# A change to a kernel

A Trainium2 kernel in Tile. Each change is traced through the code before it is run; then its result is given, and at the end why.

## The inputs

From the reference program:

~~~python
kernel_name = 'mk_gnn_resnorm_d4_gnn_r8_47b7a5'
~~~

The reference program's inputs, by name, type and shape:

~~~text
x: float32 [12500, 64]
src: int32 [412500]
dst: int32 [412500]
edge_attr_32: float32 [412500, 32]
edge_type_64: int32 [412500]
edge_weight1: float32 [412500, 1]
L0_gnn_basis: float32 [64, 64, 64]
L0_gnn_comp: float32 [64, 64]
L0_gnn_bias: float32 [64]
L0_gnn_res_w: float32 [64, 64]
L0_gnn_res_b: float32 [64]
L0_gnn_gamma: float32 [64]
L0_gnn_beta: float32 [64]
L1_gnn_W1: float32 [64, 128]
L1_gnn_b1: float32 [128]
L1_gnn_W2: float32 [128, 64]
L1_gnn_b2: float32 [64]
L2_gnn_mW1: float32 [160, 128]
L2_gnn_mb1: float32 [128]
L2_gnn_mW2: float32 [128, 64]
L2_gnn_mb2: float32 [64]
L2_gnn_uW1: float32 [128, 128]
L2_gnn_ub1: float32 [128]
L2_gnn_uW2: float32 [128, 64]
L2_gnn_ub2: float32 [64]
~~~

## The kernel

This version passes the check below. Parts that the changes do not touch are left out, as marked.

~~~python
from contextlib import ExitStack
import numpy as np
import concourse.bacc as bacc
import concourse.bass as bass
import concourse.tile as tile
from concourse import mybir
from concourse.bass_utils import run_bass_kernel_spmd
from concourse.masks import make_identity
F32 = mybir.dt.float32
F16 = mybir.dt.float16
BF16 = mybir.dt.bfloat16
I32 = mybir.dt.int32
F8 = mybir.dt.float8e4
AF = mybir.ActivationFunctionType
OP = mybir.AluOpType
AX = mybir.AxisListType
PSUM = bass.MemoryType.PSUM
DRAM = bass.MemoryType.DRAM
EPS = 1e-5
D = 64
R = 64
H = 128
DE = 32
BK = 125
CT = 28
UT = 14
RW = 643
GQ = 5
SB = 4
XS = 4096.0
BIG = 1 << 20
class Dims:
    def __init__(self, N, E):
        self.N, self.E = N, E
        self.NB = N // BK
        self.T = -(-E // 128)
        self.EP = self.T * 128
        self.NCH = -(-self.T // CT)
        self.TP = self.NCH * CT
        self.NR = -(-E // RW)
        self.KLR = max(self.EP, self.NR * RW) + 256
        self.GPB = BK // GQ
        self.NG = self.NB * self.GPB
        assert N % BK == 0 and self.NB % 4 == 0
    def tiles(self, c):
        return min(CT, self.T - c * CT)
FIRST = (
# ... lines 48 to 51 left out
WEIGHTS = (
# ... lines 53 to 71 left out
def pack(inp, spec):
    cols = []
    for _, w, rows in spec:
        c = np.zeros((128, w), np.float32)
        for r, v in rows(inp).items():
            c[r : r + v.shape[0]] = v
        cols.append(c)
    return np.concatenate(cols, axis=1)
def host_layout(inp, N, E):
    d = Dims(N, E)
    def pad(a, n, v):
        out = np.full((n,) + a.shape[1:], v, a.dtype)
        out[: a.shape[0]] = a
        return out
    def chunked(a, v):
        a = pad(a, d.EP, v)
        cols = []
        for c in range(d.NCH):
            n = d.tiles(c)
            s = c * CT * 128
            cols.append(a[s : s + n * 128].reshape(128, n))
        return pad(np.concatenate(cols, axis=1).T, d.TP, v).T
    src, dst = inp["src"], inp["dst"]
    ety = inp["edge_type_64"]
    w = inp["edge_weight1"].reshape(-1)
    attr = pad(inp["edge_attr_32"], d.EP, 0)
    dstp = pad(dst, d.EP, BIG)
    djp = np.full((d.NCH, CT * 128), BIG, dst.dtype)
    ajp = np.zeros((d.NCH, DE, CT * 128), attr.dtype)
    for c in range(d.NCH):
        n = d.tiles(c)
        s = c * CT * 128
# ... lines 104 to 131 left out
    )
    return {k: np.ascontiguousarray(v) for k, v in a.items()}
class Gnn:
    def __init__(self, tc, N, E, ap, out, ctx, stop=None):
        self.tc, self.nc, self.d, self.ap, self.out = tc, tc.nc, Dims(N, E), ap, out
        self.ctx = ctx
        self.cp = ctx.enter_context(tc.tile_pool(name="cp", bufs=1))
        self.dr = ctx.enter_context(tc.tile_pool(name="dr", bufs=1, space=DRAM))
    def setup(self):
        nc, d, cp, dr, ap = self.nc, self.d, self.cp, self.dr, self.ap
        def const(name, shape, dt=F32):
            return cp.tile(shape, dt, name=name)
        self.ident = const("ident", [128, 128])
        make_identity(nc, self.ident)
        self.II = const("II", [128, D])
        nc.vector.tensor_add(self.II, self.ident[:, 0:D], self.ident[:, D:128])
        self.II2 = const("II2", [128, 2 * D])
        nc.vector.tensor_copy(self.II2[:, 0:D], self.II)
        nc.vector.tensor_copy(self.II2[:, D : 2 * D], self.II)
        self.iota = const("iota", [128, 128])
        nc.gpsimd.iota(
            self.iota, pattern=[[1, 128]], base=0, channel_multiplier=0,
            allow_small_or_imprecise_dtypes=True,
        )
        self.iota16 = const("iota16", [128, 512], F16)
        nc.gpsimd.iota(
            self.iota16, pattern=[[1, 512]], base=0, channel_multiplier=0,
            allow_small_or_imprecise_dtypes=True,
        )
        self.iotap = const("iotap", [128, 1])
        nc.gpsimd.iota(
            self.iotap, pattern=[[1, 1]], base=0, channel_multiplier=1,
            allow_small_or_imprecise_dtypes=True,
        )
        self.ones = const("ones", [128, 128])
        nc.vector.memset(self.ones, 1.0)
        self.ident8 = const("ident8", [128, 128], F8)
        nc.vector.tensor_copy(self.ident8, self.ident, saturate=False)
        self.m15 = const("m15", [128, 1])
        nc.vector.memset(self.m15, -15.0)
        def unpack(name, spec, eng):
            t = const(name, [128, sum(w for _, w, _ in spec)])
            eng.dma_start(t, ap[name])
            o = 0
            for n, w, _ in spec:
                setattr(self, n, t[:, o : o + w])
                o += w
        unpack("first", FIRST, nc.sync)
        unpack("weights", WEIGHTS, nc.scalar)
        self.compT, self.rw2 = self.compT[:D], self.rw2[:D]
        self.bias, self.mW2T, self.mb2, self.uW1b = (
            t[:D] for t in (self.bias, self.mW2T, self.mb2, self.uW1b)
        )
        self.Wc, self.uW1a = self.Wc[:DE], self.uW1a[: D + 1]
        self.Wm = const("Wm", [H, H])
        self.Wab = const("Wab", [D, 2 * H])
        nc.gpsimd.tensor_copy(self.Wab[:, 0:H], self.Wa[:D])
        nc.gpsimd.tensor_copy(self.Wab[:, H : 2 * H], self.Wb[:D])
        base_bi = const("base_bi", [128, d.NCH], I32)
        nc.scalar.dma_start(base_bi, ap["base"])
        self.base_bi, self.base_i = base_bi, base_bi[0:1, :]
        self.bp = const("bp", [128, d.NCH])
        nc.vector.tensor_scalar(self.bp, base_bi, self.iotap[:, 0:1], None, op0=OP.add)
        self.dl = const("dl", [128, d.TP])
        self.badcol = const("badcol", [128, 20])
        nc.vector.memset(self.badcol, 0.0)
        self.bad = const("bad", [1, 1], I32)
        self.deg = const("deg", [BK, d.NB])
        self.dinv = const("dinv", [BK, d.NB])
        self.din2 = const("din2", [BK, d.NB])
        self.dout2 = const("dout2", [BK, d.NB])
        self.cflag = const("cflag", [128, d.NB, GQ])
        self.rp5 = const("rp5", [1, d.NG], I32)
        self.zt = dr.tile([d.N * R, D], F32, name="zt")
        self.KL = dr.tile([d.KLR, 2], F32, name="KL")
        self.rpd = dr.tile([1, d.N + 128], F32, name="rpd")
        self.rp5d = dr.tile([1, d.NG], I32, name="rp5d")
        self.degd = dr.tile([1, d.N], F32, name="degd")
        self.Cd = [
            dr.tile([BK, SB, d.NB * BK], F8, name=f"Cd{b}") for b in range(d.NB // SB)
        ]
        self.dinvd = dr.tile([1, d.N], F32, name="dinvd")
        self.Pd = dr.tile([d.N, H], F32, name="Pd")
        self.Qd = dr.tile([d.N + 128, H], F32, name="Qd")
        self.x2Td = dr.tile([D, d.N], F32, name="x2Td")
        self.x2d = dr.tile([BK, d.NB * D], F32, name="x2d")
    def prep(self, pp, pool, rowp):
        nc, d, ap = self.nc, self.d, self.ap
        NB = d.NB
        rfi = pool.tile([BK, d.NR], I32, name="rfi")
        nc.scalar.dma_start(rfi, ap["rf"][0:1, :].to_broadcast([BK, d.NR]))
        rff = pool.tile([BK, d.NR], F32, name="rff")
        nc.vector.tensor_copy(rff, rfi)
        nval = pool.tile([BK, NB], F32, name="nval")
# ... lines 226 to 229 left out
        m = pool.tile([BK, NB], F32, name="m")
        scr = pool.tile([BK, max(RW, d.NR)], BF16, name="scr")
        for b in range(NB):
            nc.vector.tensor_scalar(
                scr[:, : d.NR], rff, nval[:, b : b + 1], None, op0=OP.is_lt, op1=OP.add,
                accum_out=m[:, b : b + 1],
            )
            if b % 4 == 3:
                yield
        ridx = pool.tile([BK, NB], I32, name="ridx")
        nc.vector.tensor_scalar(ridx, m, 1.0, 0.0, op0=OP.subtract, op1=OP.max)
        cnt = pool.tile([BK, NB], F32, name="cnt")
        for b in range(NB):
            rif = rowp.tile([BK, RW], F32, name="rif", bufs=3)
# ... lines 244 to 247 left out
            nc.vector.tensor_scalar(
                scr[:, :RW], rif, nval[:, b : b + 1], None, op0=OP.is_lt, op1=OP.add,
                accum_out=cnt[:, b : b + 1],
            )
            if b % 4 == 3:
                yield
        rp = pool.tile([BK, NB], F32, name="rp")
        nc.vector.scalar_tensor_tensor(rp, ridx, float(RW), cnt, op0=OP.mult, op1=OP.add)
        pt = pp.tile([128, 128], F32, name="pt")
        nc.tensor.matmul(pt[:NB, :BK], rp, self.ident[:BK, :BK], start=True, stop=True)
        rpT = pool.tile([NB, BK], F32, name="rpT")
        nc.vector.tensor_copy(rpT, pt[:NB, :BK])
        rpTi = pool.tile([NB, d.GPB], I32, name="rpTi")
        nc.vector.tensor_copy(rpTi, rpT[:, 0::GQ])
        nc.sync.dma_start(self.rp5d.rearrange("o (b g) -> (o b) g", g=d.GPB), rpTi)
        nc.sync.dma_start(self.rp5, self.rp5d)
        nc.sync.dma_start(self.rpd[:, 0 : d.N].rearrange("o (b p) -> (o b) p", p=BK), rpT)
        ce = pool.tile([1, 128], F32, name="ce")
        nc.vector.memset(ce, float(d.E))
        nc.sync.dma_start(self.rpd[:, d.N :], ce)
        rpn = pool.tile([NB, BK], F32, name="rpn")
        nc.sync.dma_start(rpn, self.rpd[:, 1 : d.N + 1].rearrange("o (b p) -> (o b) p", p=BK))
        gs = pool.tile([NB, d.GPB], F32, name="gs")
        nc.vector.tensor_sub(gs, rpn[:, GQ - 1 :: GQ], rpT[:, 0::GQ])
        degT = pool.tile([NB, BK], F32, name="degT")
        nc.vector.tensor_sub(degT, rpn, rpT)
# ... lines 274 to 276 left out
        nc.vector.tensor_scalar(gs, gs, 256.0, None, op0=OP.is_gt)
        nc.vector.tensor_reduce(self.badcol[:NB, 0:1], gs, axis=AX.X, op=OP.max)
        bn = pool.tile([1, d.NCH], I32, name="bn")
        nc.scalar.dma_start(bn, ap["basex"])
        bdf = pool.tile([1, d.NCH], F32, name="bdf")
        nc.vector.tensor_sub(bdf, bn, self.base_i)
        nc.vector.tensor_scalar(bdf, bdf, 127.0, None, op0=OP.is_gt)
        nc.vector.tensor_reduce(self.badcol[0:1, 1:2], bdf, axis=AX.X, op=OP.max)
    def flag(self, pp, pool):
        nc = self.nc
        nc.vector.tensor_reduce(self.badcol[:, 2:3], self.cflag.rearrange("p b i -> p (b i)"), axis=AX.X, op=OP.max)
        bc = pool.tile([128, 1], F32, name="bc")
        nc.vector.tensor_reduce(bc, self.badcol, axis=AX.X, op=OP.max)
        nc.vector.tensor_scalar(bc, bc, 1.0, None, op0=OP.min)
        pt = pp.tile([128, 128], F32, name="pt")
        nc.tensor.matmul(pt[:1, :1], bc, self.ones[:, 0:1], start=True, stop=True)
        nc.vector.tensor_scalar(self.bad, pt[:1, :1], 1.0, None, op0=OP.min)
    def beside_table(self, pp, pool, rowp):
        nc, d, ap = self.nc, self.d, self.ap
# ... lines 296 to 298 left out
        for t0 in range(0, d.TP, q):
            t1 = min(d.TP, t0 + q)
            n = t1 - t0
            sl = slice(t0, t1)
            nc.scalar.dma_start(self.w_t[:, sl], ap["w_t"][:, sl])
            s = rowp.tile([128, q], I32, name="es")
            e = rowp.tile([128, q], I32, name="ee")
            t = rowp.tile([128, q], I32, name="ed")
# ... lines 307 to 320 left out
    def make_dinv(self, pool, pp, degT):
        nc, NB = self.nc, self.d.NB
        nc.sync.dma_start(self.degd.rearrange("o (b p) -> (o b) p", p=BK), degT)
        pt = pp.tile([128, 128], F32, name="pt")
        nc.tensor.matmul(pt[:BK, :NB], degT, self.ident[:NB, :NB], start=True, stop=True)
        nc.vector.tensor_copy(self.deg, pt[:BK, :NB])
        dgT = pool.tile([NB, BK], F32, name="dgT")
        nc.vector.tensor_scalar(dgT, degT, 1.0, 1.0, op0=OP.add, op1=OP.max)
        nc.scalar.activation(dgT, dgT, AF.Sqrt)
        nc.vector.reciprocal(dgT, dgT)
        nc.sync.dma_start(self.dinvd.rearrange("o (b p) -> (o b) p", p=BK), dgT)
        dg = pool.tile([BK, NB], F32, name="dg")
        nc.vector.tensor_scalar(dg, self.deg, 1.0, 1.0, op0=OP.add, op1=OP.max)
        nc.scalar.activation(dg, dg, AF.Sqrt)
        nc.vector.reciprocal(self.dinv, dg)
        mx = pool.tile([BK, 2], F32, name="mx")
        nc.vector.tensor_reduce(mx[:, 0:1], dg, axis=AX.X, op=OP.max)
        nc.vector.tensor_reduce(mx[:, 1:2], self.dinv, axis=AX.X, op=OP.max)
        pt = pp.tile([128, 128], F32, name="pt")
        nc.tensor.matmul(pt[:2, :BK], mx, self.ident[:BK, :BK], start=True, stop=True)
        mr = pool.tile([2, 1], F32, name="mr")
        nc.vector.tensor_reduce(mr, pt[:2, :BK], axis=AX.X, op=OP.max)
        mb = pool.tile([2, 128], F32, name="mb")
        nc.vector.tensor_copy(mb, mr[:, 0:1].to_broadcast([2, 128]))
        sq = pool.tile([128, H], F32, name="sq")
        fr = pool.tile([128, 3], F32, name="fr")
# ... lines 347 to 352 left out
        pt = pp.tile([128, 128], F32, name="pt")
        nc.tensor.matmul(pt[:, 0:3], self.ones, fr, start=True, stop=True)
        nc.tensor.matmul(pt[:, 4:6], mb, self.ident[:2, :2], start=True, stop=True)
        b = pool.tile([128, 6], F32, name="bnd")
        nc.scalar.activation(b[:, 0:3], pt[:, 0:3], AF.Sqrt)
        nc.vector.tensor_copy(b[:, 4:6], pt[:, 4:6])
        t = pool.tile([128, 1], F32, name="bt")
# ... lines 360 to 363 left out
        nc.vector.tensor_scalar(t, t, b[:, 1:2], b[:, 5:6], op0=OP.mult, op1=OP.mult)
        nc.vector.tensor_scalar(t, t, 2.0**-14, 1e-30, op0=OP.mult, op1=OP.max)
        r = pool.tile([128, 1], F32, name="br")
        nc.vector.reciprocal(r, t)
        nc.vector.tensor_scalar(self.din2, self.dinv, r[:BK, :], None, op0=OP.mult)
        nc.vector.tensor_scalar(self.dout2, self.dinv, t[:BK, :], None, op0=OP.mult)
    def keys(self, pool):
# ... lines 371 to 373 left out
        for i in range(-(-d.T // q)):
            a, b = i * q, min(d.T, (i + 1) * q)
            n = b - a
            s = pool.tile([128, q], I32, name="ks", bufs=1)
            nc.scalar.dma_start(s[:, :n], ap["src_n"][:, a:b])
            t = pool.tile([128, q], I32, name="kd", bufs=1)
            nc.scalar.dma_start(t[:, :n], ap["dst_n"][:, a:b])
            u = pool.tile([128, q], I32, name="kx", bufs=1)
            nc.scalar.dma_start(u[:, :n], ap["dstx_n"][:, a:b])
            hi = pool.tile([128, q], I32, name="khi", bufs=1)
# ... lines 384 to 386 left out
            kl = pool.tile([128, q, 2], F32, name="kkl", bufs=1)
# ... lines 388 to 394 left out
            f = pool.tile([128, q], F32, name="kf", bufs=1)
            nc.vector.tensor_tensor(f[:, :n], t[:, :n], u[:, :n], op=OP.is_gt)
            nc.vector.tensor_reduce(self.badcol[:, 3 + i : 4 + i], f[:, :n], axis=AX.X, op=OP.max)
            yield
        npad = d.KLR - d.EP
        pw = -(-npad // 128)
        kp = pool.tile([128, pw, 2], F32, name="kp", bufs=1)
        nc.vector.memset(kp, float(1 << 22))
        full = npad // pw
        nc.scalar.dma_start(
            self.KL[d.EP : d.EP + full * pw, :].rearrange("(p t) v -> p t v", t=pw), kp[:full]
        )
        rest = npad - full * pw
        if rest:
            nc.scalar.dma_start(
                self.KL[d.EP + full * pw :, :].rearrange("(p t) v -> p t v", t=rest), kp[:1, :rest]
            )
    def rel_weights(self, pool, zp, pp):
        nc, d, ap = self.nc, self.d, self.ap
        M1 = self.M1 = pool.tile([2 * D, R, D], BF16, name="M1")
        M3 = self.M3 = pool.tile([2 * D, R, D], BF16, name="M3w")
        lo, up = slice(0, D), slice(D, 2 * D)
        for q in range(8):
            bas = zp.tile([R, 8, 2 * D], F32, name="bas")
            (nc.sync if q % 2 else nc.scalar).dma_start(
                bas.rearrange("b o i -> b (o i)"), self.ap["basis"][:, 1024 * q : 1024 * q + 1024]
            )
            ps = pp.tile([128, 1024], F32, name="zps2")
# ... lines 423 to 426 left out
            w1 = zp.tile([2 * D, 8, R], BF16, name="w1")
# ... lines 428 to 430 left out
            r = zp.tile([2 * D, 8, R], F32, name="wr")
            nc.vector.tensor_tensor(r, pv, w1, op=OP.subtract)
            w2 = zp.tile([2 * D, 8, R], BF16, name="w2")
# ... lines 434 to 436 left out
    def rel_table(self, zp, zb_, pp, beside):
# ... lines 438 to 441 left out
        for g in range(-(-d.N // 512)):
            n0, n1 = 512 * g, min(d.N, 512 * g + 512)
            w = n1 - n0
            xg = zp.tile([2 * D, 512], F32, name="xg")
# ... lines 446 to 448 left out
            x1 = zp.tile([2 * D, 512], BF16, name="zx1")
            nc.scalar.activation(x1[:, :w], xg[:, :w], AF.Copy)
            x3 = zp.tile([2 * D, 512], BF16, name="zx3")
            nc.gpsimd.tensor_copy(x3[lo, :w], x1[lo, :w])
            nc.vector.tensor_tensor(xg[:, :w], xg[:, :w], x1[:, :w], op=OP.subtract)
            x2 = zp.tile([2 * D, 512], BF16, name="zx2")
            nc.scalar.activation(x2[:, :w], xg[:, :w], AF.Copy)
            nc.vector.tensor_tensor(x3[up, :w], xg[up, :w], x2[up, :w], op=OP.subtract)
            for k in range(-(-w // 128)):
                a, b = 128 * k, min(w, 128 * k + 128)
                zb = zb_.tile([128, R * D], F32, name="zb")
                for q in range(4):
                    ps = pp.tile([128, 1024], F32, name="zps2")
# ... lines 462 to 469 left out
                    if q % 2:
                        nc.vector.tensor_copy(o, ps[: b - a, :])
                    else:
                        nc.scalar.activation(o, ps[: b - a, :], AF.Copy)
                nc.sync.dma_start(ztn[n0 + a : n0 + b, :], zb[: b - a, :])
# ... lines 475 to 477 left out
    def residual(self, pp, xg, n0, n1):
        nc = self.nc
        ps = pp.tile([128, 1024], F32, name="zps2")
        nc.tensor.matmul(ps[:, : n1 - n0], self.rw2, xg[:, : n1 - n0], start=True, stop=True)
        nc.scalar.activation(
            self.agg[D:128, n0:n1], ps[D:128, : n1 - n0], AF.Relu, bias=self.resb[D:128, :]
        )
    def layer0(self, jp, gp, sp, kp, cpool, pl, pc):
        nc, d, ap = self.nc, self.d, self.ap
        idx, w = self.idx0, self.w_t
        groups = list(range(d.NG))
        state = {}
        def check():
            if state.get("check"):
                Cf, b, i = state["check"].pop(0)
                n = d.NB * d.GPB
                nc.sync.dma_start(
                    self.Cd[b // SB][:, b % SB, i * n : (i + 1) * n], Cf[:BK, i * n : (i + 1) * n]
                )
                junk = jp.tile([128, n], F8, name="junk")
                nc.scalar.activation(
                    junk, Cf[:, i * n : (i + 1) * n], AF.Relu, bias=self.m15,
                    accum_out=self.cflag[:, b, i : i + 1], saturate=False,
                )
        def count_group(g):
            b, k = divmod(g, d.GPB)
            if k % 4 == 1:
                check()
            if k == 0:
                state["C"] = cpool.tile([128, d.NB, BK], F8, name="C")
            C = state["C"]
            off = nc.sync.value_load(self.rp5[0:1, g : g + 1], min_val=0, max_val=d.KLR - 256)
            t = kp.tile([128, 2, 2], F32, name="kt", bufs=24)
            nc.sync.dma_start(t, self.KL[bass.ds(off, 256), :].rearrange("(p j) v -> p j v", j=2))
            ps = pc.tile([128, GQ * d.NB], F32, name="cps")
            for j in range(2):
                hm = kp.tile([128, GQ * d.NB], BF16, name="hm")
                nc.vector.tensor_scalar(
                    hm, self.iota16[:, : GQ * d.NB], t[:, j, 0:1], float(-GQ * g * d.NB),
                    op0=OP.subtract, op1=OP.is_equal,
                )
                lm = kp.tile([128, 128], BF16, name="lm")
                nc.vector.tensor_scalar(
                    lm, self.iota16[:, :128], t[:, j, 1:2], None, op0=OP.is_equal
                )
                nc.tensor.matmul(ps, lm, hm, start=(j == 0), stop=(j == 1))
            nc.scalar.activation(
                C[:, :, GQ * k : GQ * k + GQ].rearrange("p h d -> p d h"),
                ps.rearrange("p (d h) -> p d h", h=d.NB), AF.Copy, saturate=False,
            )
            if k == d.GPB - 1:
                nc.vector.tensor_tensor(
                    C[:BK, b, :], C[:BK, b, :], self.ident8[:BK, :BK], op=OP.add, saturate=False
                )
                Cf = C.rearrange("p h d -> p (h d)")
                state["check"] = [(Cf, b, i) for i in range(GQ)]
        per = -(-d.NG // max(1, d.NCH - 2))
        for c in range(d.NCH):
            n, t0 = d.tiles(c), c * CT
            G = gp.tile([128, CT, D], F32, name="G")
            for j in range(n):
                nc.gpsimd.indirect_dma_start(
                    out=G[:, j, :], out_offset=None, in_=self.zt,
                    in_offset=bass.IndirectOffsetOnAxis(ap=idx[:, t0 + j : t0 + j + 1], axis=0),
                )
            ps = pl.tile([D, 128], F32, name="aps")
            for u0 in range(0, n, UT):
                m = min(UT, n - u0)
                sl = slice(t0 + u0, t0 + u0 + m)
                S = sp.tile([128, UT, 128], F32, name="S")
                nc.vector.tensor_tensor(
                    S[:, :m, :], self.dl[:, sl].unsqueeze(2).to_broadcast([128, m, 128]),
                    self.iota[:, None, :128].to_broadcast([128, m, 128]), op=OP.is_equal,
                )
                nc.vector.tensor_tensor(
                    G[:, u0 : u0 + m, :], G[:, u0 : u0 + m, :],
                    w[:, sl].unsqueeze(2).to_broadcast([128, m, D]), op=OP.mult,
                )
                for j in range(m):
                    nc.tensor.matmul(
                        ps, G[:, u0 + j, :], S[:, j, :],
                        start=(u0 + j == 0), stop=(u0 + j == n - 1),
                    )
            for g in groups[:per]:
                count_group(g)
            groups = groups[per:]
            off = nc.vector.value_load(self.base_i[0:1, c : c + 1], min_val=0, max_val=d.N - 1)
            a = self.agg[0:D, bass.ds(off, 128)]
            nc.vector.tensor_add(a, a, ps)
        for g in groups:
            count_group(g)
        while state["check"]:
            check()
    def norm(self, pool, y, out, n, tag=""):
        nc = self.nc
        s = pool.tile([BK, n], F32, name="lns" + tag)
        nc.vector.tensor_reduce(s, y, axis=AX.X, op=OP.add)
        nc.vector.tensor_scalar(s, s, 1.0 / D, None, op0=OP.mult)
        nc.vector.tensor_tensor(y, y, s.unsqueeze(2).to_broadcast([BK, n, D]), op=OP.subtract)
        q = pool.tile([BK, n, D], F32, name="lnq" + tag)
        nc.scalar.activation(q, y, AF.Square)
        v = pool.tile([BK, n], F32, name="lnv" + tag)
        nc.vector.tensor_reduce(v, q, axis=AX.X, op=OP.add)
        nc.vector.tensor_scalar(v, v, 1.0 / D, EPS, op0=OP.mult, op1=OP.add)
        nc.scalar.activation(v, v, AF.Sqrt)
        nc.vector.reciprocal(v, v)
        nc.vector.tensor_tensor(out, y, v.unsqueeze(2).to_broadcast([BK, n, D]), op=OP.mult)
    def split2(self, y, dst):
        nc = self.nc
        nc.scalar.activation(dst[:, :, 0:D], y, AF.Copy)
        nc.vector.tensor_tensor(dst[:, :, D : 2 * D], y, dst[:, :, 0:D], op=OP.subtract)
    def finish0(self, pool, wp, pp, pst, table=None):
        nc, d, ap = self.nc, self.d, self.ap
        NB, A, x1 = d.NB, self.agg, self.x1
        NS, W = NB // SB, SB * BK
        nc.scalar.dma_start(x1, ap["x_nb"].rearrange("p (b f) -> p b f", f=D))
        st = pool.tile([128, NS, 6], F32, name="st")
        for s in range(NS):
            sl = slice(s * W, s * W + W)
            nc.scalar.activation(A[0:D, sl], A[0:D, sl], AF.Relu, bias=self.bias)
            ps = pp.tile([128, 512], F32, name="yps")
            nc.tensor.matmul(ps[:, :W], self.II2, A[:, sl], start=True, stop=True)
            nc.vector.bn_stats(st[:, s, :], ps[:, :W])
        mv = pool.tile([128, 2], F32, name="mv0")
        nc.vector.bn_aggr(mv, st)
        rs = pool.tile([128, 1], F32, name="rs0")
# ... lines 604 to 607 left out
        sh = pool.tile([128, 1], F32, name="sh0")
        nc.vector.tensor_tensor(sh, mv[:, 0:1], rs, op=OP.mult)
        nc.vector.tensor_tensor(sh, self.beta, sh, op=OP.subtract)
        dg = pool.tile([128, D], F32, name="dg2")
        nc.vector.tensor_scalar(dg, self.II, rs[:, 0:1], None, op0=OP.mult)
        ps = pst.tile([1, D], F32, name="shp")
        nc.tensor.matmul(ps, sh[:D], self.ident[:D, :D], start=True, stop=True)
        sr = pool.tile([1, D], F32, name="shr")
        nc.vector.tensor_copy(sr, ps)
        dx = pool.tile([BK, NB], F32, name="dx")
        nc.vector.tensor_scalar(dx, self.dinv, XS if table is None else 1.0, None, op0=OP.mult)
        for p0 in range(0, NS, 5):
            p1 = min(NS, p0 + 5)
            n, sl = SB * (p1 - p0), slice(SB * p0, SB * p1)
            y = wp.tile([BK, 5 * SB, D], F32, name="y")
            for s in range(p0, p1):
                ps = pp.tile([128, 512], F32, name="yps")
                pv = ps[:BK, : SB * D].rearrange("p (k f) -> p k f", f=D)
                for k in range(SB):
                    b = SB * s + k
                    nc.tensor.matmul(
                        pv[:, k, :], A[:, BK * b : BK * b + BK], dg, start=True, stop=False
                    )
                    nc.tensor.matmul(pv[:, k, :], self.ones[0:1, :BK], sr, start=False, stop=True)
                nc.vector.tensor_tensor(
                    y[:, SB * (s - p0) : SB * (s - p0) + SB, :], pv,
# ... lines 634 to 640 left out
            if table is None:
                self.split2(y[:, :n, :], self.X2[:, sl, :])
            else:
                nc.sync.dma_start(table.rearrange("(b p) f -> p b f", p=BK)[:, sl, :], y[:, :n, :])
            nc.gpsimd.tensor_tensor(
                xx, xx, self.b2[:BK, None, :].to_broadcast([BK, n, D]), op=OP.add
            )
    def spread(self, src2, cin, pm, epilogue):
        nc, d = self.nc, self.d
        NB, HB, W = d.NB, d.NB // 4, SB * BK
        todo = []
        for s in range(NB // SB):
            ps = pm.tile([128, 512], F32, name="mps")
            marks = {(i + 1) * NB // (len(todo) + 1): f for i, f in enumerate(todo)}
            for half in range(4):
                C = cin.tile([BK, SB, HB, BK], F8, name="Cin")
                nc.sync.dma_start(
                    C.rearrange("p s h d -> p s (h d)"),
                    self.Cd[s][:, :, half * HB * BK : (half + 1) * HB * BK],
                )
                for h in range(HB):
# ... lines 662 to 667 left out
                    )
            todo = epilogue(s, ps[:, :W])
        for f in todo:
            f()
    def first_conv(self, s, ps, pool, pe):
        nc, W = self.nc, SB * BK
        dv = pool.tile([128, W], F32, name="dv")
        nc.scalar.dma_start(dv, self.dinvd[0:1, s * W : s * W + W].to_broadcast([128, W]))
        t = pool.tile([128, W], F32, name="t1")
        nc.vector.scalar_tensor_tensor(t, ps, 1.0 / XS, dv, op0=OP.mult, op1=OP.mult)
        return self.hidden(s, t, pool, pe)
    def hidden(self, s, t, pool, pe, table=None):
        nc, W = self.nc, SB * BK
        K, st = t.shape[0], {}
        def f1():
            ps = pe.tile([128, 512], F32, name="eps")
            nc.tensor.matmul(ps[:, :W], self.W1[:K], t, start=True, stop=True)
            h1 = pool.tile([H, W], F32, name="h1")
            nc.scalar.activation(h1, ps[:, :W], AF.Relu, bias=self.b1)
            st["h1"] = h1
        def f2():
            ps = pe.tile([128, 512], F32, name="eps")
# ... lines 690 to 694 left out
            sl = slice(SB * s, SB * s + SB)
            f = self.din2 if table is None else self.dinv
            m = pool.tile([BK, SB, D], F32, name="m")
            nc.vector.tensor_tensor(
                m, pv, f[:, sl].unsqueeze(2).to_broadcast([BK, SB, D]), op=OP.mult
            )
            if table is None:
                self.split2(m, self.M2[:, sl, :])
            else:
                nc.sync.dma_start(table.rearrange("(b p) f -> p b f", p=BK)[:, sl, :], m)
        return [f1, f2]
    def second_conv(self, s, ps, pool, pe):
        nc, W = self.nc, SB * BK
        t = pool.tile([128, W], F32, name="t1")
        nc.scalar.activation(t, ps, AF.Copy)
        y = pool.tile([BK, SB, D], F32, name="yc")
        def f0():
            ps = pe.tile([128, 512], F32, name="eps")
            pv = ps[:BK, : SB * D].rearrange("p (k f) -> p k f", f=D)
            for k in range(SB):
                nc.tensor.matmul(
                    pv[:, k, :], t[:, BK * k : BK * k + BK], self.II, start=True, stop=True
                )
            sl = slice(SB * s, SB * s + SB)
            nc.vector.tensor_tensor(
                y, pv, self.dout2[:, sl].unsqueeze(2).to_broadcast([BK, SB, D]), op=OP.mult
            )
        return [f0] + self.update1(s, y, pool, pe)
    def update1(self, s, y, pool, pe):
# ... lines 724 to 726 left out
        def f1():
            nc.vector.tensor_tensor(y, y, x, op=OP.add)
            self.norm(pool, y, x, SB)
        def f2():
            ps = pe.tile([128, 512], F32, name="eps")
# ... lines 732 to 736 left out
            xT = pool.tile([D, W], F32, name="xT")
# ... lines 738 to 746 left out
        def f3(i):
            ps = pe.tile([128, 512], F32, name="eps")
# ... lines 749 to 755 left out
            for table, o in ((self.Pd, 0), (self.Qd, H)):
                t = pool.tile([BK, 2, H], F32, name="pq")
# ... lines 758 to 768 left out
    def layer2(self, gp, ap_, sp, qp, pp, pa):
        nc, d, ap = self.nc, self.d, self.ap
        pend = []
        for c in range(d.NCH):
            n, t0 = d.tiles(c), c * CT
            offq = nc.sync.value_load(self.base_i[0:1, c : c + 1], min_val=0, max_val=d.N - 1)
            Q = qp.tile([128, H], F32, name="Q")
            nc.sync.dma_start(Q, self.Qd[bass.ds(offq, 128), :])
            pacc = pa.tile([H, 128], F32, name="pacc")
            for u0 in range(0, n, UT):
                m = min(UT, n - u0)
                sl = slice(t0 + u0, t0 + u0 + m)
                G = gp.tile([128, UT, H], F32, name="G2")
# ... lines 782 to 787 left out
                at = ap_.tile([DE, UT, 128], F32, name="at")
# ... lines 789 to 792 left out
                db = ap_.tile([128, UT * 128], I32, name="db")
# ... lines 794 to 797 left out
                ST = sp.tile([128, UT, 128], F32, name="ST")
# ... lines 799 to 802 left out
                S = sp.tile([128, UT, 128], F32, name="S2")
# ... lines 804 to 807 left out
                for j0 in range(0, m, 4):
                    k = min(4, m - j0)
                    ps = pp.tile([128, 4, H], F32, name="pre")
# ... lines 811 to 817 left out
                    nc.scalar.activation(g, g, AF.Relu)
                def scatter(G=G, S=S, m=m, u0=u0, n=n, pacc=pacc, c=c):
                    for j in range(m):
                        nc.tensor.matmul(
                            pacc, G[:, j, :], S[:, j, :],
                            start=(u0 + j == 0), stop=(u0 + j == n - 1),
                        )
                    if u0 + m == n:
                        off = nc.vector.value_load(
                            self.base_i[0:1, c : c + 1], min_val=0, max_val=d.N - 1
                        )
                        a = self.agg[:, bass.ds(off, 128)]
                        nc.vector.tensor_add(a, a, pacc)
# ... lines 831 to 835 left out
    def merge(self, pp):
        nc = self.nc
        ps = pp.tile([128, 512], F32, name="pB")
        nc.tensor.matmul(ps[:, :H], self.mW2T, self.uW1b, start=True, stop=True)
        nc.vector.tensor_copy(self.Wm, ps[:, :H])
        ps = pp.tile([128, 512], F32, name="pB")
        nc.tensor.matmul(ps[: D + 1, :H], self.mb2, self.uW1b, start=True, stop=True)
        nc.vector.tensor_copy(self.uW1a[D : D + 1, :], ps[D : D + 1, :H])
    def finish2(self, pool, p2, p3):
        nc, d, W = self.nc, self.d, SB * BK
        NS = d.NB // SB
        self.merge(p2)
        for p0 in range(0, NS, 2):
            p1 = min(NS, p0 + 2)
            n, sl = SB * (p1 - p0), slice(SB * p0, SB * p1)
            y = pool.tile([BK, 2 * SB, D], F32, name="y3")
            x2 = pool.tile([BK, 2 * SB, D], F32, name="x2f")
# ... lines 853 to 856 left out
            for s in range(p0, p1):
                xT = pool.tile([D + 1, W], F32, name="xT2")
                nc.sync.dma_start(xT[:D], self.x2Td[:, W * s : W * s + W])
                nc.sync.dma_start(xT[D : D + 1], self.degd[:, W * s : W * s + W])
                pB = p2.tile([H, 512], F32, name="pB")
# ... lines 862 to 865 left out
                u1 = pool.tile([H, W], F32, name="u1")
                nc.scalar.activation(u1, pB[:, :W], AF.Relu, bias=self.ub1)
                pC = p3.tile([BK, SB, D], F32, name="pC")
# ... lines 869 to 875 left out
            m = pool.tile([BK, n], F32, name="m3_")
# ... lines 877 to 879 left out
            sq = pool.tile([BK, 2 * SB, D], F32, name="sq3")[:, :n, :]
            nc.scalar.activation(sq, y, AF.Square)
            v = pool.tile([BK, n], F32, name="v3")
            nc.vector.tensor_reduce(v, sq, axis=AX.X, op=OP.add)
            r = pool.tile([BK, n], F32, name="r3")
# ... lines 885 to 890 left out
            q = pool.tile([BK, n], F32, name="q3")
# ... lines 892 to 897 left out
            o = pool.tile([BK, 2 * SB, D], F32, name="o3")[:, :n, :]
# ... lines 899 to 902 left out
    def slow_sum(self, width, messages, gp, sp, pq):
        nc, tc, d = self.nc, self.tc, self.d
        nk = self.agg.shape[1] // 128
        kb = gp.tile([128, nk], F32, name="kb")
# ... lines 907 to 911 left out
        with tc.For_i(0, d.NCH, 1) as c:
            dc = gp.tile([128, CT], I32, name="dc")
            nc.sync.dma_start(dc, self.ap["dst_t"][:, bass.ds(c * CT, CT)])
            di = gp.tile([128, CT, 128], F32, name="di")
# ... lines 916 to 919 left out
            M = messages(c, dc, gp)
            with tc.For_i(0, nk, 1) as k:
                S = sp.tile([128, CT, 128], F32, name="Ss")
                nc.vector.tensor_scalar(S, di, kb[:, bass.ds(k, 1)], None, op0=OP.is_equal)
                ps = pq.tile([128, 128], F32, name="sps")
# ... lines 925 to 931 left out
    def gathered(self, table, idx, G, width):
        for j in range(CT):
            self.nc.gpsimd.indirect_dma_start(
                out=G[:, j, 0:width], out_offset=None, in_=table,
                in_offset=bass.IndirectOffsetOnAxis(ap=idx[:, j : j + 1], axis=0),
            )
    def general(self):
        nc, tc, d, ap = self.nc, self.tc, self.d, self.ap
        NB, tp = d.NB, tc.tile_pool
        Xd = self.dr.tile([d.N, D], F32, name="Xd")
        Md = self.dr.tile([d.N, D], F32, name="Md")
        self.general_parts(Xd, Md)
    def general_parts(self, Xd, Md):
        nc, tc, d, ap = self.nc, self.tc, self.d, self.ap
        NB, tp = d.NB, tc.tile_pool
        def chunk(name, c, gp, dt=I32):
            t = gp.tile([128, CT], dt, name="s_" + name)
            nc.sync.dma_start(t, ap[name][:, bass.ds(c * CT, CT)])
            return t
        def messages0(c, dc, gp):
            s, e, w = chunk("src_t", c, gp), chunk("et_t", c, gp), chunk("w_t", c, gp, F32)
            nc.vector.scalar_tensor_tensor(s, s, float(R), e, op0=OP.mult, op1=OP.add)
            G = gp.tile([128, CT, D + 1], F32, name="sG")
            nc.vector.memset(G[:, :, D : D + 1], 1.0)
            self.gathered(self.zt, s, G, D)
            nc.vector.tensor_tensor(
                G[:, :, 0:D], G[:, :, 0:D], w.unsqueeze(2).to_broadcast([128, CT, D]), op=OP.mult
            )
            return G
        def messages1(table):
            def f(c, dc, gp):
                s = chunk("src_t", c, gp)
                G = gp.tile([128, CT, D], F32, name="sG")
                self.gathered(table, s, G, D)
                return G
            return f
        def messages2(c, dc, gp):
            s = chunk("src_t", c, gp)
            dx = gp.tile([128, CT], I32, name="dx")
            nc.vector.tensor_scalar(dx, dc, float(d.N - 1), None, op0=OP.min)
            at = gp.tile([DE, CT, 128], F32, name="sat")
            nc.sync.dma_start(
# ... lines 974 to 976 left out
            G = gp.tile([128, CT, H], F32, name="sG2")
            Gq = gp.tile([128, CT, H], F32, name="sGq")
# ... lines 979 to 981 left out
            for j0 in range(0, CT, 4):
                ps = self.pre_ps.tile([128, 4, H], F32, name="spre")
# ... lines 984 to 986 left out
                nc.vector.tensor_tensor(g, g, ps, op=OP.add)
            nc.vector.tensor_scalar(G, G, 0.0, None, op0=OP.max)
            return G
        def summed(width, messages):
            with ExitStack() as c1:
                gp = c1.enter_context(tp(name="sg", bufs=1))
                sp = c1.enter_context(tp(name="ss", bufs=2))
                pq = c1.enter_context(tp(name="sq", bufs=2, space=PSUM))
                self.pre_ps = c1.enter_context(tp(name="sq2", bufs=2, space=PSUM))
                self.slow_sum(width, messages, gp, sp, pq)
        nk = -(-d.N // 128)
        with ExitStack() as c0:
            aggp = c0.enter_context(tp(name="saggp", bufs=1))
            self.agg = aggp.tile([128, nk * 128], F32, name="sagg")
            self.x1 = aggp.tile([BK, NB, D], F32, name="sx1")
            summed(D + 1, messages0)
            nc.sync.dma_start(self.degd, self.agg[D : D + 1, 0 : d.N])
            with ExitStack() as c1:
                pool = c1.enter_context(tp(name="sd", bufs=1))
                zp = c1.enter_context(tp(name="sdz", bufs=2))
                pp = c1.enter_context(tp(name="sdp", bufs=2, space=PSUM))
                degT = pool.tile([NB, BK], F32, name="sdegT")
                nc.sync.dma_start(degT, self.degd.rearrange("o (b p) -> (o b) p", p=BK))
                self.make_dinv(pool, pp, degT)
                for n0 in range(0, d.N, 512):
                    n1 = min(d.N, n0 + 512)
                    xg = zp.tile([D, 512], F32, name="sxg")
                    nc.sync.dma_start(xg[:, : n1 - n0], ap["xT"][:, n0:n1])
                    self.residual(pp, xg, n0, n1)
            with ExitStack() as c1:
                pool = c1.enter_context(tp(name="sf0", bufs=1))
                wp = c1.enter_context(tp(name="sf0w", bufs=1))
                pp = c1.enter_context(tp(name="sf0p", bufs=4, space=PSUM))
                pst = c1.enter_context(tp(name="sf0s", bufs=1, space=PSUM))
                self.finish0(pool, wp, pp, pst, table=Xd)
            for table, stages in ((Xd, 1), (Md, 2)):
                summed(D, messages1(table))
                with ExitStack() as c1:
                    ep = c1.enter_context(tp(name="sep", bufs=2))
                    pe = c1.enter_context(tp(name="spe", bufs=2, space=PSUM))
                    W = SB * BK
                    for s in range(NB // SB):
                        own = ep.tile([BK, SB, D], F32, name="own")
# ... lines 1030 to 1032 left out
                        ps = pe.tile([128, 512], F32, name="eps")
# ... lines 1034 to 1040 left out
                        y = ep.tile([BK, SB, D], F32, name="yc")
# ... lines 1042 to 1047 left out
                        if stages == 2:
                            todo = self.update1(s, y, ep, pe)
                        else:
                            ps = pe.tile([128, 512], F32, name="eps")
# ... lines 1052 to 1056 left out
                            t = ep.tile([D, W], F32, name="t1")
                            nc.vector.tensor_copy(t, ps[:D, :W])
                            todo = self.hidden(s, t, ep, pe, table=Md)
                        for f in todo:
                            f()
            summed(H, messages2)
            with ExitStack() as c1:
                pool = c1.enter_context(tp(name="sf2", bufs=2))
                p2 = c1.enter_context(tp(name="sf2b", bufs=2, space=PSUM))
                p3 = c1.enter_context(tp(name="sf2c", bufs=2, space=PSUM))
                self.finish2(pool, p2, p3)
    def run(self):
        nc, tc, d, ap = self.nc, self.tc, self.d, self.ap
        NB = d.NB
        tp = tc.tile_pool
        self.setup()
        with ExitStack() as c0:
            aggp = c0.enter_context(tp(name="aggp", bufs=1))
            self.agg = aggp.tile([128, d.N + 128], F32, name="agg0")
# ... lines 1076 to 1078 left out
            self.idx0 = edgep.tile([128, d.TP], I32, name="idx0")
            self.w_t = edgep.tile([128, d.TP], F32, name="w_t")
            with ExitStack() as c1:
                p1 = c1.enter_context(tp(name="pz", bufs=1))
                pz = c1.enter_context(tp(name="psz", bufs=3, space=PSUM))
                pr = c1.enter_context(tp(name="psr", bufs=2, space=PSUM))
                with tp(name="wz", bufs=2) as wz:
                    self.rel_weights(p1, wz, pz)
                zp = c1.enter_context(tp(name="zp", bufs=2))
# ... lines 1088 to 1090 left out
            with ExitStack() as c1:
                jp = c1.enter_context(tp(name="l0", bufs=1))
                gp = c1.enter_context(tp(name="l0g", bufs=3))
                sp = c1.enter_context(tp(name="l0s", bufs=2))
                kp = c1.enter_context(tp(name="l0k", bufs=6))
                cpool = c1.enter_context(tp(name="l0c", bufs=2))
                pl = c1.enter_context(tp(name="l0p", bufs=2, space=PSUM))
                pc = c1.enter_context(tp(name="l0q", bufs=4, space=PSUM))
                with tc.manual_schedule(engines={mybir.EngineType.DVE, mybir.EngineType.SP}):
                    self.layer0(jp, gp, sp, kp, cpool, pl, pc)
            edges.close()
            with tp(name="fl", bufs=1) as fl, tp(name="flp", bufs=1, space=PSUM) as flp:
                self.flag(flp, fl)
            l1 = ExitStack()
            l1p = l1.enter_context(tp(name="l1", bufs=1, side="right"))
            self.x1 = l1p.tile([BK, NB, D], F32, name="x1")
            self.X2 = l1p.tile([BK, NB, 2 * D], F16, name="X2")
            with ExitStack() as c1:
                pool = c1.enter_context(tp(name="f0", bufs=1))
                wp = c1.enter_context(tp(name="f0w", bufs=2))
                pp = c1.enter_context(tp(name="f0p", bufs=4, space=PSUM))
                pst = c1.enter_context(tp(name="f0s", bufs=1, space=PSUM))
                self.finish0(pool, wp, pp, pst)
        with ExitStack() as c1:
            m2p = c1.enter_context(tp(name="m2p", bufs=1))
            self.M2 = m2p.tile([BK, NB, 2 * D], F16, name="M2")
            cin = c1.enter_context(tp(name="cin", bufs=5))
            ep = c1.enter_context(tp(name="ep", bufs=2))
            pm = c1.enter_context(tp(name="pm", bufs=3, space=PSUM))
            pe = c1.enter_context(tp(name="pe1", bufs=4, space=PSUM))
            self.spread(self.X2, cin, pm, lambda s, ps: self.first_conv(s, ps, ep, pe))
            zq = m2p.tile([128, H], F32, name="zq")
# ... lines 1123 to 1126 left out
        with ExitStack() as c0:
            aggp = c0.enter_context(tp(name="aggp2", bufs=1))
            self.agg = aggp.tile([128, d.N + 128], F32, name="agg2")
            nc.vector.memset(self.agg, 0.0)
            self.srci = aggp.tile([128, d.TP], I32, name="srci")
            nc.sync.dma_start(self.srci, ap["src_t"])
            with ExitStack() as c1:
                gp = c1.enter_context(tp(name="l2g", bufs=4))
                ap_ = c1.enter_context(tp(name="l2a", bufs=2))
                sp = c1.enter_context(tp(name="l2s", bufs=2))
                qp = c1.enter_context(tp(name="l2q", bufs=3))
                pp = c1.enter_context(tp(name="l2p", bufs=4, space=PSUM))
                pa = c1.enter_context(tp(name="l2b", bufs=2, space=PSUM))
                with tc.manual_schedule(engines={mybir.EngineType.DVE, mybir.EngineType.SP}):
                    self.layer2(gp, ap_, sp, qp, pp, pa)
            with ExitStack() as c1:
                pool = c1.enter_context(tp(name="f2", bufs=2))
                p2 = c1.enter_context(tp(name="f2b", bufs=2, space=PSUM))
                p3 = c1.enter_context(tp(name="f2c", bufs=2, space=PSUM))
                self.finish2(pool, p2, p3)
        bad = nc.values_load(self.bad[0:1, 0:1], min_val=0, max_val=1)
        with tc.If(bad > 0):
            self.general()
def gnn(tc, N, E, ap, out):
    with ExitStack() as ctx:
        Gnn(tc, N, E, ap, out, ctx).run()
def kernel(**inputs):
    inp = {k: np.asarray(v) for k, v in inputs.items()}
    N, E = inp["x"].shape[0], inp["src"].shape[0]
    arrays = host_layout(inp, N, E)
    nc = bacc.Bacc("TRN2", target_bir_lowering=False, num_devices=1)
    aps = {
        k: nc.dram_tensor("in_" + k, a.shape, mybir.dt.from_np(a.dtype), kind="ExternalInput").ap()
        for k, a in arrays.items()
    }
    out = nc.dram_tensor("out", (BK, N // BK * D), F32, kind="ExternalOutput").ap()
    with tile.TileContext(nc) as tc:
        gnn(tc, N, E, aps, out)
    r = run_bass_kernel_spmd(nc, [{"in_" + k: a for k, a in arrays.items()}], core_ids=[0])
    o = r.results[0]["out"]
    return np.ascontiguousarray(o.reshape(BK, N // BK, D).transpose(1, 0, 2)).reshape(N, D)
~~~

## The check

Each version is built for the chip and then run in the instruction-level simulator with its race detector on. The run must end, and the outputs must be finite and agree with the reference within bounds. A version can fail by a data race, a semaphore race, a deadlock, NaN or inf, wrong values, a read of memory that it has not written, or a refusal by the build. The simulator fills memory that was never written with NaN and refuses most reads of bytes that still belong to an earlier tile. Tile gives a tile its slot at its first write; tiles of one tag take their slots in the order in which the code first writes them, while other ready work may be reordered; a deadlock over slots is found when the kernel is built. The race detector takes semaphore waits and drains, with what follows from them, as order. Queue order serves between TensorE's matmuls and transposes, except in the row-tile case below; on another engine it does not order a compute instruction's write after an earlier compute instruction's read, whatever the distance. It also counts as data races, when nothing orders them, two engines on one PSUM bank and 32-partition quadrant, reads included; two matmuls from different row tiles of one tiling mode into one bank and quadrant; and two Pool instructions in which different Q7 cores both read or both write the same 16 partitions, the cores being counted from each operand's start partition. A wait on an engine's compute instruction covers its earlier compute instructions. Most reads of SBUF or PSUM bytes last written under another tensor's name are refused, padding included.

## Change 1, to the kernel above

~~~diff
--- before.py
+++ after.py
@@ -200,7 +200,7 @@
         self.dinv = const("dinv", [BK, d.NB])
         self.din2 = const("din2", [BK, d.NB])
         self.dout2 = const("dout2", [BK, d.NB])
-        self.cflag = const("cflag", [128, d.NB, GQ])
+        self.cflag = const("cflag", [128, d.NB, 10])
         self.rp5 = const("rp5", [1, d.NG], I32)
         self.zt = dr.tile([d.N * R, D], F32, name="zt")
         self.KL = dr.tile([d.KLR, 2], F32, name="KL")
@@ -487,21 +487,29 @@
         idx, w = self.idx0, self.w_t
         groups = list(range(d.NG))
         state = {}
+        NP = 10
+        n8 = -(-d.NB * BK // NP)
+        def diagonal():
+            C, b = state["done"]
+            nc.vector.tensor_tensor(
+                C[:BK, b, :], C[:BK, b, :], self.ident8[:BK, :BK], op=OP.add, saturate=False
+            )
+            Cf = C.rearrange("p h d -> p (h d)")
+            state["check"] = [(Cf, b, i) for i in range(NP)]
         def check():
-            if state.get("check"):
-                Cf, b, i = state["check"].pop(0)
-                n = d.NB * d.GPB
-                nc.sync.dma_start(
-                    self.Cd[b // SB][:, b % SB, i * n : (i + 1) * n], Cf[:BK, i * n : (i + 1) * n]
-                )
-                junk = jp.tile([128, n], F8, name="junk")
-                nc.scalar.activation(
-                    junk, Cf[:, i * n : (i + 1) * n], AF.Relu, bias=self.m15,
-                    accum_out=self.cflag[:, b, i : i + 1], saturate=False,
-                )
+            Cf, b, i = state["check"].pop(0)
+            a, e = i * n8, min(d.NB * BK, (i + 1) * n8)
+            nc.sync.dma_start(self.Cd[b // SB][:, b % SB, a:e], Cf[:BK, a:e])
+            junk = jp.tile([128, n8], F8, name="junk")
+            nc.scalar.activation(
+                junk[:, : e - a], Cf[:, a:e], AF.Relu, bias=self.m15,
+                accum_out=self.cflag[:, b, i : i + 1], saturate=False,
+            )
         def count_group(g):
             b, k = divmod(g, d.GPB)
-            if k % 4 == 1:
+            if b and k == 2:
+                diagonal()
+            if b and k > 2 and k % 2 and state["check"]:
                 check()
             if k == 0:
                 state["C"] = cpool.tile([128, d.NB, BK], F8, name="C")
@@ -511,12 +519,12 @@
             nc.sync.dma_start(t, self.KL[bass.ds(off, 256), :].rearrange("(p j) v -> p j v", j=2))
             ps = pc.tile([128, GQ * d.NB], F32, name="cps")
             for j in range(2):
-                hm = kp.tile([128, GQ * d.NB], BF16, name="hm")
+                hm = kp.tile([128, GQ * d.NB], BF16, name="hm", bufs=10)
                 nc.vector.tensor_scalar(
                     hm, self.iota16[:, : GQ * d.NB], t[:, j, 0:1], float(-GQ * g * d.NB),
                     op0=OP.subtract, op1=OP.is_equal,
                 )
-                lm = kp.tile([128, 128], BF16, name="lm")
+                lm = kp.tile([128, 128], BF16, name="lm", bufs=10)
                 nc.vector.tensor_scalar(
                     lm, self.iota16[:, :128], t[:, j, 1:2], None, op0=OP.is_equal
                 )
@@ -526,12 +534,8 @@
                 ps.rearrange("p (d h) -> p d h", h=d.NB), AF.Copy, saturate=False,
             )
             if k == d.GPB - 1:
-                nc.vector.tensor_tensor(
-                    C[:BK, b, :], C[:BK, b, :], self.ident8[:BK, :BK], op=OP.add, saturate=False
-                )
-                Cf = C.rearrange("p h d -> p (h d)")
-                state["check"] = [(Cf, b, i) for i in range(GQ)]
-        per = -(-d.NG // max(1, d.NCH - 2))
+                state["done"] = (C, b)
+        per = -(-d.NG // max(1, d.NCH - 1))
         for c in range(d.NCH):
             n, t0 = d.tiles(c), c * CT
             G = gp.tile([128, CT, D], F32, name="G")
@@ -541,7 +545,7 @@
                     in_offset=bass.IndirectOffsetOnAxis(ap=idx[:, t0 + j : t0 + j + 1], axis=0),
                 )
             ps = pl.tile([D, 128], F32, name="aps")
-            for u0 in range(0, n, UT):
+            def weigh(u0):
                 m = min(UT, n - u0)
                 sl = slice(t0 + u0, t0 + u0 + m)
                 S = sp.tile([128, UT, 128], F32, name="S")
@@ -553,19 +557,25 @@
                     G[:, u0 : u0 + m, :], G[:, u0 : u0 + m, :],
                     w[:, sl].unsqueeze(2).to_broadcast([128, m, D]), op=OP.mult,
                 )
-                for j in range(m):
-                    nc.tensor.matmul(
-                        ps, G[:, u0 + j, :], S[:, j, :],
-                        start=(u0 + j == 0), stop=(u0 + j == n - 1),
-                    )
-            for g in groups[:per]:
-                count_group(g)
-            groups = groups[per:]
+                return [(u0 + j, S[:, j, :]) for j in range(m)]
+            def products(todo):
+                for j, S in todo:
+                    nc.tensor.matmul(ps, G[:, j, :], S, start=(j == 0), stop=(j == n - 1))
+            todo = weigh(0)
+            for i in range(per):
+                if i == per // 3 and n > UT:
+                    todo += weigh(UT)
+                if groups:
+                    count_group(groups.pop(0))
+                k = min(len(todo), 2) if i < per - 1 else len(todo)
+                products(todo[:k])
+                todo = todo[k:]
             off = nc.vector.value_load(self.base_i[0:1, c : c + 1], min_val=0, max_val=d.N - 1)
             a = self.agg[0:D, bass.ds(off, 128)]
             nc.vector.tensor_add(a, a, ps)
         for g in groups:
             count_group(g)
+        diagonal()
         while state["check"]:
             check()
     def norm(self, pool, y, out, n, tag=""):
@@ -1095,8 +1105,8 @@
                 kp = c1.enter_context(tp(name="l0k", bufs=6))
                 cpool = c1.enter_context(tp(name="l0c", bufs=2))
                 pl = c1.enter_context(tp(name="l0p", bufs=2, space=PSUM))
-                pc = c1.enter_context(tp(name="l0q", bufs=4, space=PSUM))
-                with tc.manual_schedule(engines={mybir.EngineType.DVE, mybir.EngineType.SP}):
+                pc = c1.enter_context(tp(name="l0q", bufs=6, space=PSUM))
+                with tc.manual_schedule():
                     self.layer0(jp, gp, sp, kp, cpool, pl, pc)
             edges.close()
             with tp(name="fl", bufs=1) as fl, tp(name="flp", bufs=1, space=PSUM) as flp:
~~~

### Trace

1. Hunks in order.
   - `cflag` grows from `[128, NB, GQ]` to `[128, NB, 10]` in `cp`.
   - `check` is cut into ten pieces of `n8` columns. The diagonal add moves into `diagonal()`. Calls move to k == 2 and to odd k > 2 of the following block.
   - `hm` and `lm` get `bufs=10` instead of the pool's 6.
   - The end of a block now only stores `state["done"]`, and `per` divides by NCH-1.
   - The chunk body becomes `weigh(u0)` and `products(todo)`, interleaved with `count_group`.
   - `diagonal()` is called once after all groups.
   - PSUM pool `l0q` goes from 4 to 6 bufs, and `manual_schedule()` loses its engine set.

2. Do the ten pieces tile C exactly? `n8 = -(-d.NB * BK // NP)`. NB is a multiple of 4, so NB*125/10 = 12.5*NB is an integer: 50 for NB = 4, 1000 for NB = 80. For NB = 80, i = 0 gives 0:1000, i = 5 gives 5000:6000 and i = 9 gives 9000:10000. No piece is empty, and `Cd` rows `[BK, SB, NB*BK]` are filled completely. `spread` reads whole quarters of that tensor, and every byte has a writer.

3. Is every `cflag` column written before `flag` reduces it? `flag` rearranges "p b i -> p (b i)", so all NB*10 columns are read. Columns come from `accum_out=self.cflag[:, b, i : i + 1]`, i = 0..9. GPB is 25, so k runs 0..24 and the odd k above 2 are 3, 5, ..., 23: eleven chances for ten pieces, and the list is empty after k = 21. The eleventh chance is stopped by `and state["check"]`. The last block has no successor. The final `diagonal()` followed by `while state["check"]` covers it.

4. Which C and b does `diagonal` see? Block 0 stores (C0, 0) at k = 24. In block 1, k = 0 replaces only `state["C"]`; at k = 2 `state["done"]` is still (C0, 0), and `state["check"]` gets ten entries of C0. Block 1's own store comes at k = 24. In a middle block, say 40, k = 2 handles 39. At the end, NB-1 is handled once. No KeyError: the `state["check"]` lookup needs b nonzero and k > 2, and k == 2 of that block has set it.

5. Do two C slots suffice? C0 is last read at k = 21 of block 1. C2's first write is the ACT copy at k = 0 of block 2, later in the code. C1 has the other slot meanwhile. The release of C0 depends on SP DMAs and ACT reads already issued, whose waits are on the DVE add at k = 2. No cycle there.

6. The diagonal add on DVE reads what ACT wrote in block b's groups and is read by the SP DMA and by ACT. All are accesses through tile C or a view of it, so Tile orders them. `junk` has one slot, written only by ACT at widths up to n8, and nobody reads it. Each rewrite is ordered by the slot's release.

7. Chunk loop, taking NG = 2000 and NCH = 45 as an example: per = ceil(2000/44) = 46. i = 0: `todo` has j = 0..13, and two products follow each group, so the list empties after i = 6. i = 15 (`per // 3`): `weigh(UT)` adds j = 14..27, drained by i = 21. At i = 45 the rest, none, is flushed. Does a tiny `per` break it? per = 1: i = 0 equals 1//3 = 0, both halves are loaded, and `i < per - 1` is false, so everything is flushed. For every per at least 1, `per // 3` lies inside the range. A short final chunk with n at most 14 skips the second weigh, and `weigh(0)` has n entries.

8. Start and stop flags: j ascends from 0, `start=(j == 0)`, `stop=(j == n - 1)`, one group per `aps`. Between its matmuls come `cps` matmuls with start. Could a count group's start clear the bits of the open group? The Trainium skill's PSUM page limits the clear to the 2 KiB bank of the output and the quadrants written. Tile pads each PSUM tile to a bank, so `aps` and `cps` never share one. `iota16` has 512 columns and is sliced to 5*NB, so `cps` is one bank.

9. Bank total: `l0p` 2 plus `l0q` 6 is 8, exactly the eight banks. The earlier `psz` and `psr` pools belong to a closed stack, and `flp` opens after this stack closes. It fits.

10. Closure names: `ps` in `products` is `layer0`'s `aps`; `count_group` has a local `ps`. `check` binds `a, e` locally, `diagonal` binds `C, b` locally. `n`, `t0`, `G` are read by `weigh` and `products` only inside their own iteration. `products` unpacks S from its list, so each j keeps its own slice.

11. Slots of S: two, and a chunk uses at most two. The next chunk's `weigh(0)` comes after all earlier products in the code. G has three, each finished within its chunk. DVE scales G[14:28] in place while PE may read G[0:14]: disjoint bytes. Each matmul on the second half is traced after the multiply.

12. Does full code order deadlock? `manual_schedule()` with no set presumably fixes every engine; its default is not printed. Under code order each wait names something earlier: PE waits on DVE and Pool gathers of this chunk, ACT on PE, DVE's `agg` add on the flush, SP's Cd store on the earlier diagonal add, SP's kt load on a release 24 groups back. A graph whose edges all point backwards has no cycle. With a smaller engine set, the slot needs remain the same.

13. The last groups: per*(NCH-1) covers NG, so the trailing `for g in groups` is empty for NCH above 1. `if groups:` protects the pops. The `agg` add still follows all n products of its chunk.

14. Space: for NB = 80, `hm` adds 4*800 B, `lm` 4*256 B, `cflag` 1600 B, and `junk` shrinks by 1000 B. That is about 5 KB against layer 0 tiles near 110 KB. Parts of `run` and the weight specs are left out, so the complete total cannot be formed.

15. Operands: all kinds of instruction existed before; only widths and places moved. No Pool compute instruction is new and no PSUM operand is added to Pool.

16. Weighing: slots, flags, indices and banks all close. The riskiest new access is the delayed `diagonal()` write into C, which is then read in ten pieces; it is closed by `state["done"] = (C, b)` and by k = 21 preceding the slot's reuse. What stays open is the default of `manual_schedule()` and unprinted space. The forecast is a pass.

Verdict before the run: it passes the check (chance of passing: 84 in 100).

### Result

The version passed the check.

## Why change 1 passed

A near version read memory that it had not written, or went out of bounds:

~~~text
RuntimeError: Attempt to read data for sbuf tensor C_6042 (id: 706) accessed memory that's potentially conflicting with
  - zb_5096 (line 459, 
~~~

From that version to this one:

~~~diff
--- before.py
+++ after.py
@@ -534,5 +534,6 @@
                 ps.rearrange("p (d h) -> p d h", h=d.NB), AF.Copy, saturate=False,
             )
-            state["done"] = (C, b)
+            if k == d.GPB - 1:
+                state["done"] = (C, b)
         per = -(-d.NG // max(1, d.NCH - 1))
         for c in range(d.NCH):
~~~

The delicate point is which tile `diagonal()` picks up. It runs at `if b and k == 2:` and unpacks `state["done"]`. The printed version stores that pair only under `if k == d.GPB - 1:`, so in block 1 it still names block 0's C, whose 25 groups have filled all 125 columns. `k == 0` has by then replaced only `state["C"]`.

The near version stored `(C, b)` after every group. At `k == 2` of block 1 the pair was therefore block 1's own C, stored at `k == 1`. Only groups 0 and 1 had copied into it, at `C[:, :, GQ * k : GQ * k + GQ]`, which covers columns 0 to 9. The add reads `C[:BK, b, :]`, all 125 columns. Columns 10 to 124 had no writer under C's name. The message says a read of `C_6042` met bytes of `zb_5096`, the `rel_table` tile that held them before. The message does not name the reading instruction; the add is the likely one, as the first read of C in code order.

The deciding rule comes from the check and the message: most reads of SBUF or PSUM bytes last written under another tensor's name are refused. In the passing version the ten pieces go out at odd k from 3 to 21, before block 2 reuses the slot.

The trace in hindsight. The forecast was right. Step 4 decided it: "`k = 0` replaces only `state["C"]`; at k = 2 `state["done"]` is still (C0, 0)". The near run confirms that this is the sensitive line. Step 5 adds the reuse of the slot, with the last piece at k = 21.

Recounted: n8 of 50 and 1000, eleven odd k, per = 46, eight banks, and 4824 bytes of growth in step 14. That step's "near 110 KB" is reached only with `agg0` counted: at NB = 80 the layer 0 pools hold 67,784 bytes, and 108,296 with it.

Step 12 guessed the default of `manual_schedule()`, and step 14 could not total the space. The pass shows for the build that there is no deadlock and enough room; it does not show what the default is. It settles nothing about the chip.

To carry over. When finishing work on a double-buffered tile is postponed into the next tile's loop, check that the saved handle is stored only once the tile is complete, and replay the first trips to see which tile and which written columns the delayed read meets.
